# A change to a kernel

A Trainium2 kernel in raw Bass. Each change is traced through the code before it is run; then its result is given, and at the end why.

## The inputs

The reference program's inputs, by name, type and shape:

~~~text
x: float32 [8, 128, 512]
ctx_4096: float32 [8, 128, 512]
mask_BxSxS2_bk0: bool [8, 128, 128]
mask_BxSxS2_ff0: float32 [8, 128, 128]
L0_xattn_position_bias: float32 [32, 128, 128]
L0_xattn_ln_weight: float32 [512]
L0_xattn_w_q: float32 [4096, 512]
L0_xattn_w_k: float32 [4096, 512]
L0_xattn_w_v: float32 [4096, 512]
L0_xattn_w_out: float32 [512, 4096]
L0_ffn_W_org: float32 [512, 512]
L0_ffn_lora_down: float32 [8, 512, 64]
L0_ffn_lora_up: float32 [8, 64, 512]
L0_ffn_lora_keys: float32 [8, 128]
L0_ffn_Wq: float32 [128, 512]
L1_xattn_Wq: float32 [512, 512]
L1_xattn_Wk: float32 [512, 128]
L1_xattn_Wv: float32 [512, 128]
L1_xattn_Wo: float32 [512, 512]
L1_ffn_Wq: float32 [64, 512]
L1_ffn_Wr: float32 [48, 64]
L1_ffn_aux_keys: float32 [128, 64]
L1_ffn_aux_values: float32 [128, 512]
L1_ffn_Wvd: float32 [32, 512]
L1_ffn_Wvu: float32 [512, 32]
L1_ffn_Wu1: float32 [128, 512]
L1_ffn_bu1: float32 [128]
L1_ffn_Wu2: float32 [1, 128]
L1_ffn_bu2: float32 [1]
L1_ffn_gate_w1: float32 []
L1_ffn_gate_bias: float32 []
L1_ffn_log_rel: float32 [128]
L2_xattn_conv_w: float32 [1, 2, 7]
L2_xattn_bn_gamma: float32 [1]
L2_xattn_bn_beta: float32 [1]
L2_ffn_W_base: float32 [512, 512]
L2_ffn_b_base: float32 [512]
L2_ffn_W_router: float32 [8, 512]
L2_ffn_lora_A: float32 [8, 16, 512]
L2_ffn_lora_B: float32 [8, 512, 16]
L3_xattn_wq: float32 [512, 4096]
L3_xattn_wk: float32 [512, 1024]
L3_xattn_wv: float32 [512, 1024]
L3_xattn_wo: float32 [4096, 512]
L3_ffn_route_w: float32 [8, 512]
L3_ffn_A: float32 [8, 16, 512]
L3_ffn_Bw: float32 [8, 512, 16]
~~~

## The kernel

This version passes the check below. Parts that the changes do not touch are left out, as marked.

~~~python
import numpy as np
import concourse.bass as bass
from concourse import mybir
from contextlib import ExitStack
F32 = mybir.dt.float32
F32R = mybir.dt.float32r
U8 = mybir.dt.uint8
ALU = mybir.AluOpType
ACT = mybir.ActivationFunctionType
AX = mybir.AxisListType
P = 128
B = 8
D = 512
DC = D // P
T = B * P
# ... lines 16 to 31 left out
class Core:
# ... lines 33 to 45 left out
        self.psum = ctx.enter_context(nc.psum_tensor("bank", [P, 8, 512], F32))
        self.bank = [self.psum[:, n, :] for n in range(8)]
# ... lines 48 to 60 left out
    def hold_first(self, ctx):
        self.cin = self.pair(ctx, "ctx", [P, DC, T])
# ... lines 63 to 80 left out
def norm_stage(core, xn, xt, loads, act_first=None, pool_then=None, act_then=None, dve_then=None, banks=B,
               pe_first=None, pe_then=None):
# ... lines 83 to 160 left out
class Handover:
    def __init__(self, core, sem, xn, xt, bank_of, split=True):
        self.core, self.xn, self.xt, self.bank_of = core, xn, xt, bank_of
        self.copied = sem("copied")
        self.ring = xn.shape[1]
# ... lines 166 to 168 left out
        core = self.core
# ... lines 170 to 175 left out
        core = self.core
# ... lines 177 to 180 left out
        core = self.core
# ... lines 182 to 189 left out
    def scale(self, act, b):
        core = self.core
        act.wait_ge(self.shift_done, b + 1)
        if b >= self.ring:
            act.wait_ge(core.xt_full, B * self.n + b - self.ring + 1)
        act.activation(self.xn[:, b % self.ring, :], core.x[:, b, :], ACT.Identity, bias=self.shift[:, b:b + 1],
                       scale=core.rstd[:, b:b + 1]).then_inc(core.xn_done, 1)
    def turn(self, pe, b):
        core = self.core
        pe.wait_ge(core.xn_done, B * self.n + b + 1)
        for c in range(DC):
            mm = pe.transpose(self.bank_of(b)[:, c * P:(c + 1) * P], self.xn[:, b % self.ring, c * P:(c + 1) * P],
# ... lines 202 to 204 left out
        core = self.core
# ... lines 206 to 211 left out
        core = self.core
# ... lines 213 to 223 left out
class L0Ffn:
    RING = (0, 1, 4, 5)
    def __init__(self, core, dram, ctx):
        E, R, EC = 8, 64, 4
        self.core, self.dram, self.E, self.R, self.EC = core, dram, E, R, EC
# ... lines 229 to 233 left out
        self.w_q = pair("w_q", [P, DC, P])
# ... lines 235 to 254 left out
        self.pieces = [("L0f_wq", self.w_q, 0, DC, P)]
# ... lines 256 to 263 left out
        _, w, first, chunks, _ = self.pieces[n]
        return w[s][:, first:first + chunks, :]
    def load(self, sp, n):
        name, w, first, chunks, width = self.pieces[n]
# ... lines 268 to 296 left out
    def tensor(self, pe, added, first_added):
        core, bank, xt, h, ring = self.core, self.core.bank, self.xt, self.h, self.RING
        w_q, w_down, w_org, w_up = self.w_q, self.w_down, self.w_org, self.w_up
        def query_half(half):
            pe.wait_ge(core.xt_copied, B * self.norm.n + (half + 1) * BH)
            for c in range(DC):
                mm = product(pe, bank[2 + half][:, :], [w_q[s][:, c, :] for s in range(2)],
                             [xt[s][:, c, half * HALF:(half + 1) * HALF] for s in range(2)], c == 0, c == DC - 1)
            mm.then_inc(self.query_full, 1)
        def low_rank(n):
            j, half = n // 2, n % 2
            wait(pe, self.ring_drained, n - 3)
            for c in range(DC):
                mm = product(pe, bank[ring[n % 4]][:, :], [w_down[s][:, c, j * P:(j + 1) * P] for s in range(2)],
# ... lines 311 to 333 left out
        for b in range(B):
            part = slice(b * P, (b + 1) * P)
            wait(pe, self.ring_drained, 8 + b - 3)
            for c in range(DC):
                product(pe, bank[ring[b % 4]][:, :], [xt[s][:, c, part] for s in range(2)],
# ... lines 339 to 341 left out
            for j in range(self.EC):
                mm = product(pe, bank[ring[b % 4]][:, :], [h[s][:, j, part] for s in range(2)],
                             [w_up[s][:, j, :] for s in range(2)], False, j == self.EC - 1)
            mm.then_inc(self.ring_full, 1)
    def vector(self, dve, between):
        core, x, bank, h, ring = self.core, self.core.x, self.core.bank, self.h, self.RING
# ... lines 348 to 367 left out
        for n in range(8):
            j, half = n // 2, n % 2
            dve.wait_ge(self.ring_full, n + 1)
            dve.tensor_tensor(h[0][:, j, half * HALF:(half + 1) * HALF].rearrange("p (b t) -> p b t", b=BH),
                              bank[ring[n % 4]][:, :].rearrange("p (b t) -> p b t", b=BH),
# ... lines 373 to 375 left out
            for y in range(BH):
                b = half * BH + y
                last = dve.scalar_tensor_tensor(
                    h[1][:, j, b * P:(b + 1) * P], bank[ring[n % 4]][:, y * P:(y + 1) * P], coef_t[:, j, b:b + 1],
                    as_f32(h[0][:, j, b * P:(b + 1) * P]), ALU.mult, ALU.subtract)
            last.then_inc(self.ring_drained, 1)
        for b in range(B):
            dve.wait_ge(self.ring_full, 8 + b + 1)
            dve.tensor_tensor(x[:, b, :], x[:, b, :], bank[ring[b % 4]][:, :], ALU.add).then_inc(self.ring_drained, 1)
# ... lines 385 to 387 left out
def l0_layer(core, dram):
    nc, x, bank = core.nc, core.x, core.bank
    core.norms += 1
    core.powers += 1
    with ExitStack() as ctx:
# ... lines 393 to 397 left out
        qin = pair("qin", [P, DC, T])
        cin = core.cin
# ... lines 400 to 444 left out
        def ring_at(t, what):
            first = isinstance(t, int) and t == 0
            return PER * t + OFFSET[what] + (8 if first and what == "qk1" else 0)
# ... lines 448 to 460 left out
        with nc.Block() as block:
# ... lines 462 to 597 left out
            def _(pe):
                def project(at, bk, w, n_w, src, n):
                    wait(pe, ring_drained, at - 3)
                    part = slice(n * HALF, (n + 1) * HALF)
                    for c in range(DC):
                        mm = product(pe, bank[bk][:, :], [w[s][:, n_w, c, :] for s in range(2)],
                                     [src[s][:, c, part] for s in range(2)], c == 0, c == DC - 1)
                    mm.then_inc(ring_full, 1)
                def value_bank(at, bk, m):
                    wait(pe, ring_drained, at - 3)
                    for b in (2 * m, 2 * m + 1):
                        for c in range(DC):
                            mm = product(pe, bank[bk][:, (b % 2) * 2 * P:(b % 2 + 1) * 2 * P],
                                         [cin[s][:, c, b * P:(b + 1) * P] for s in range(2)],
# ... lines 612 to 624 left out
                def scores(h, needed):
                    pe.wait_ge(ring_drained, needed)
# ... lines 627 to 657 left out
                def step(t, j, at, project_next, weigh_last):
                    h = 4 * t + j
                    v = v_a if j in (1, 2) else v_b
                    w = w_qk[(j + 1) % 2]
                    scores(h, own_qk(t, j) + 4)
                    if weigh_last:
                        transpose_probs(h - 1, (j + 1) % 2)
                    if project_next:
                        project(at, 0, w, 0, qin, 0)
                    if weigh_last:
                        weigh_values(h - 1, v, (j + 1) % 2)
                    if project_next:
                        project(at + 1, 1, w, 0, qin, 1)
                        project(at + 2, 2, w, 1, cin, 0)
                        project(at + 3, 3, w, 1, cin, 1)
                pe.wait_ge(k0_ready, 1)
                for c in range(DC):
                    pe.wait_ge(ctx_lo, c + 1)
                    for n in range(2):
                        part = slice(n * HALF, (n + 1) * HALF)
                        mm = product(pe, bank[n][:, :], [w_qk[0][s][:, 1, c, :] for s in range(2)],
                                     [cin[s][:, c, part] for s in range(2)], c == 0, c == DC - 1)
# ... lines 680 to 692 left out
                project(6, 2, w_qk[0], 0, qin, 0)
# ... lines 694 to 696 left out
                project(7, 3, w_qk[0], 0, qin, 1)
                def turn(t, first, last):
                    pe.wait_ge(qk_ready[1], 2 * t + 1)
                    step(t, 0, ring_at(t, "qk1"), True, not first)
# ... lines 701 to 703 left out
                    step(t, 1, ring_at(t, "qk2"), True, True)
                    project_v(2 * t + 1, ring_at(t, "v_b"))
                    pe.wait_ge(qk_ready[1], 2 * t + 2)
                    step(t, 2, ring_at(t, "qk3"), True, True)
# ... lines 708 to 710 left out
                    step(t, 3, ring_at(t, "qk0"), not last, True)
# ... lines 712 to 754 left out
            def _(act):
# ... lines 756 to 780 left out
                def high_x(b):
                    act.wait_ge(core.xt_full, b + 1)
                    act.activation(qin[0][:, :, b * P:(b + 1) * P],
# ... lines 784 to 787 left out
                for c in range(DC):
                    act.wait_ge(ctx_loaded[c], 16)
                    act.activation(cin[0][:, c, :], ctx_raw[:, c, :], ACT.Copy).then_inc(ctx_hi, 1)
# ... lines 791 to 857 left out
            def _(dve):
# ... lines 859 to 877 left out
                def drain(at, bk, dst):
                    dve.wait_ge(ring_full, at + 1)
                    dve.tensor_copy(dst, bank[bk][:, :].rearrange("p (b n) -> p b n", b=dst.shape[1])
                                    if len(dst.shape) == 3 else bank[bk][:, :]).then_inc(ring_drained, 1)
                def drain_half(at, bk, dst, n):
                    drain(at, bk, dst[:, n * HALF:(n + 1) * HALF])
# ... lines 884 to 921 left out
                def step(t, j, at, drain_next, weigh_last):
                    h = 4 * t + j
                    add_bias(h, j % 2)
                    if weigh_last:
                        copy_probs(h - 1)
                    if drain_next:
                        drain_half(at, 0, q, 0)
                    if weigh_last:
                        heads_low(h - 1, (j + 1) % 2)
                    if drain_next:
                        drain_half(at + 1, 1, q, 1)
                    normalise(h, j % 2)
                    if drain_next:
                        drain_half(at + 2, 2, k, 0)
                        drain_half(at + 3, 3, k, 1)
# ... lines 937 to 944 left out
                def values_and_rank(at, v, i, drains):
                    for m in range(4):
                        if drains:
                            drain(at + m, m, v[:, 2 * m:2 * m + 2, :])
# ... lines 949 to 953 left out
                for c in range(DC):
                    dve.wait_ge(ctx_hi, c + 1)
                    dve.tensor_tensor(cin[1][:, c, :], ctx_raw[:, c, :], as_f32(cin[0][:, c, :]), ALU.subtract
# ... lines 957 to 974 left out
                for m in range(3):
                    drain(2 + m, (2 + m) % 4, v_a[:, 2 * m:2 * m + 2, :])
                def low_x(b):
                    dve.wait_ge(xt_hi, b + 1)
                    dve.tensor_tensor(qin[1][:, :, b * P:(b + 1) * P],
                                      bank[4 + b % BH][:, :].rearrange("p (c t) -> p c t", c=DC),
                                      as_f32(qin[0][:, :, b * P:(b + 1) * P]), ALU.subtract).then_inc(core.xt_copied, 1)
                for b in range(BH):
                    low_x(b)
                drain(5, 1, v_a[:, 6:8, :])
# ... lines 985 to 995 left out
                def turn(t, first, last):
                    step(t, 0, ring_at(t, "qk1"), True, not first)
                    add_and_rank(ring_at(t, "out_b"), 2 * t, not first)
                    step(t, 1, ring_at(t, "qk2"), True, True)
                    values_and_rank(ring_at(t, "v_b"), v_b, 2 * t, True)
                    step(t, 2, ring_at(t, "qk3"), True, True)
# ... lines 1002 to 1007 left out
                    step(t, 3, ring_at(t, "qk0"), True, True)
# ... lines 1009 to 1047 left out
def l1_attention(core, dram):
    nc, x, bank, psum = core.nc, core.x, core.bank, core.psum
    KV, G, HD = L1_GROUPS, L1_QUERIES, L1_DIM
    ROWS, COLS = 64, 32
    ROW_TILES, COL_TILES = P // ROWS, P // COLS
    UNITS = B * G
# ... lines 1054 to 1058 left out
    with ExitStack() as ctx:
# ... lines 1060 to 1063 left out
        w_q, w_o = pair("w_q", [P, DC, D]), pair("w_o", [P, G, D])
        raw = sb("raw", [P, DC, D])
        raw_loaded, w_hi, w_ready = sem("raw_loaded"), sem("w_hi"), sem("w_ready")
        q = core.cin
# ... lines 1068 to 1074 left out
        probs_t = [sb(f"probs_t{n}", [P, KV, G, P]) for n in range(2)]
        probs = [sb(f"probs{n}", [P, KV, P]) for n in range(2)]
        ot, inv = sb("ot", [P, 2, G, P]), sb("inv", [P, G * KV])
        a, at = sb("a", [P, G, KV, HD]), pair("at", [P, G, P])
# ... lines 1079 to 1093 left out
        with nc.Block() as block:
# ... lines 1095 to 1101 left out
            def _(pool):
# ... lines 1103 to 1118 left out
                split_low(0, w_q)
# ... lines 1120 to 1131 left out
            def _(pe):
                def from_context(n, done):
                    for half in range(2):
                        for c in range(DC):
                            mm = product(pe, bank[2 * n + half][:, :], [w_kv[s][:, c, n * P:(n + 1) * P] for s in range(2)],
                                         [core.cin[s][:, c, half_of(half)] for s in range(2)], c == 0, c == DC - 1)
# ... lines 1138 to 1156 left out
                for half in range(2):
                    pe.wait_ge(core.xt_copied, B * n_norm + (half + 1) * BH)
                    for g in range(G):
                        for c in range(DC):
                            mm = product(pe, q_bank(half, g)[:, :], [w_q[s][:, c, g * P:(g + 1) * P] for s in range(2)],
                                         [xt[s][:, c, half_of(half)] for s in range(2)], c == 0, c == DC - 1)
                        mm.then_inc(q_full, 1)
                pe.wait_ge(q_done, G)
# ... lines 1165 to 1170 left out
                def scores(u):
                    b, g = u // G, u % G
# ... lines 1173 to 1187 left out
                def weigh_values(b, h):
                    pe.wait_ge(t_done, G * b + G)
                    wait(pe, at_done if h == 0 else o_done, b)
                    for j in range(COL_TILES):
                        n = COL_TILES * h + j
                        mm = pe.matmul(bank[6 + h][j * COLS:(j + 1) * COLS, :].rearrange("p (g t) -> p g t", g=G),
                                       v[:, b, n, :], probs_t[b % 2][:, n, :, :], start=True, stop=True)
                    mm.then_inc(pv_full, 1)
                def turn_back(b):
                    pe.wait_ge(ot_done, b + 1)
                    for g in range(G):
# ... lines 1199 to 1202 left out
                def transpose_result(b):
                    pe.wait_ge(a_done, b + 1)
                    for g in range(G):
# ... lines 1206 to 1208 left out
                def project_out(b, part):
                    pe.wait_ge(at_done, b + 1)
                    for g in range(2 * part, 2 * part + 2):
                        mm = product(pe, bank[7][:, :], [at[s][:, g, :] for s in range(2)],
                                     [w_o[s][:, g, :] for s in range(2)], g == 0, g == G - 1)
                    if part == 1:
                        mm.then_inc(o_full, 1)
                pe.wait_ge(q_done, 2 * G)
# ... lines 1217 to 1221 left out
                for u in range(2, UNITS + 6):
                    b, phase = (u - 6) // G, (u - 6) % G
# ... lines 1224 to 1241 left out
            def _(act):
                act.wait_ge(raw_loaded, 16)
                act.activation(w_q[0][:, :, :], raw[:, :, :], ACT.Copy).then_inc(w_hi, 1)
# ... lines 1245 to 1258 left out
                for half in range(2):
# ... lines 1260 to 1262 left out
                    for g in range(G):
                        act.wait_ge(q_full, half * G + g + 1)
                        act.activation(q[0][:, g, half_of(half)], q_bank(half, g)[:, :], ACT.Copy, scale=SCALE
                                       ).then_inc(q_hi, 1)
                def copy_probs(u):
                    b, g = u // G, u % G
# ... lines 1269 to 1272 left out
                def copy_values(b):
                    act.wait_ge(pv_full, 2 * b + 2)
                    wait(act, n_full, b)
                    act.activation(ot[:, :, :, :], psum[:, 6:8, :].rearrange("p h (g t) -> p h g t", g=G), ACT.Copy
                                   ).then_inc(ot_done, 1)
                def result_high(b):
                    act.wait_ge(at_full, b + 1)
                    wait(act, o_full, b)
                    act.activation(at[0][:, :, :], bank[6][:, :].rearrange("p (g t) -> p g t", g=G), ACT.Copy
                                   ).then_inc(at_hi, 1)
                for u in range(UNITS + 4):
# ... lines 1284 to 1287 left out
                    if u >= 5 and (u - 5) % G == 0:
                        copy_values((u - 5) // G)
                    if 1 <= u <= UNITS:
                        copy_probs(u - 1)
                    if u >= 6 and (u - 6) % G == 0:
                        result_high((u - 6) // G)
            @block.vector
            def _(dve):
# ... lines 1296 to 1313 left out
                for half in range(2):
                    for g in range(G):
                        dve.wait_ge(q_hi, half * G + g + 1)
# ... lines 1317 to 1332 left out
                def divide(b):
# ... lines 1334 to 1338 left out
                    dve.tensor_tensor(a[:, :, :, :].rearrange("p g n d -> p (g n) d"), back[:, :, 0:HD],
                                      inv[:, :].rearrange("p (r o) -> p r o", o=1).to_broadcast([P, G * KV, HD]), ALU.mult
                                      ).then_inc(a_done, 1)
                def result_low(b):
                    dve.wait_ge(at_hi, b + 1)
                    dve.tensor_tensor(at[1][:, :, :], bank[6][:, :].rearrange("p (g t) -> p g t", g=G),
# ... lines 1345 to 1353 left out
                for u in range(UNITS + 6):
                    if u < UNITS:
                        shift(u)
                    b, phase = (u - 6) // G, (u - 6) % G
# ... lines 1358 to 1366 left out
class KeysAhead:
    def __init__(self, core, dram, kept, ctx):
        self.core, self.dram = core, dram
# ... lines 1370 to 1372 left out
        self.cin = core.pair(ctx, "kv_ctx", [P, DC, T])
# ... lines 1374 to 1377 left out
        self.full, self.drained = core.sem("kv_full"), core.sem("kv_drained")
        self.units = [(DC + i, j) for i in range(KV_PIECES) for j in range(4)]
        self.units += [(DC + KV_PIECES + i, j) for i in range(KV_PIECES) for j in range(B)]
# ... lines 1381 to 1385 left out
    def ends(self, item):
        return sum(1 for i, _ in self.units if i <= item)
    def flat_raw(self, i):
        return self.raw[i % 2][:, :, :].rearrange("p c d -> p (c d)")
    def target(self, i, s):
        if i < DC:
            return self.cin[s][:, i, :]
        return self.w[i % 2][s][:, :, :].rearrange("p c d -> p (c d)")
    def load(self, sp, i):
        wait(sp, self.ready, i - 1)
        if i < DC:
            sp.dma_start(self.flat_raw(i), self.dram["ctx_t"][:, i, :]).then_inc(self.loaded[i % 2], 16)
        else:
            sp.dma_start(self.raw[i % 2][:, :, :], self.dram["L3_kv"][i - DC, :, :, :]).then_inc(self.loaded[i % 2], 16)
    def high(self, act, i):
        act.wait_ge(self.loaded[i % 2], 16 * (i // 2 + 1))
        if i >= DC + 2:
            act.wait_ge(self.full, self.ends(i - 2))
        act.activation(self.target(i, 0), self.flat_raw(i), ACT.Copy).then_inc(self.hi, 1)
    def low(self, pool, i):
# ... lines 1406 to 1415 stand in the diff
                if item < DC + KV_PIECES:
                    head, half = j // 2, slice((j % 2) * HALF, (j % 2 + 1) * HALF)
                    mm = product(pe, out[:, :], [w[s][:, c, head * P:(head + 1) * P] for s in range(2)],
                                 [cin[s][:, c, half] for s in range(2)], c == 0, c == DC - 1)
                else:
                    mm = product(pe, out[:, 0:2 * P], [cin[s][:, c, j * P:(j + 1) * P] for s in range(2)],
# ... lines 1422 to 1431 stand in the diff
                act.activation(self.keys[:, 2 * (item - DC) + j // 2, half], out[:, :], ACT.Copy).then_inc(self.drained, 1)
            else:
                i = item - DC - KV_PIECES
                act.activation(self.values[:, 2 * i:2 * i + 2, j, :], out[:, 0:2 * P].rearrange("p (g d) -> p g d", g=2),
                               ACT.Copy).then_inc(self.drained, 1)
        self.copied += count
    def key_part(self, u):
        return self.keys[:, u // 2, (u % 2) * HALF:(u % 2 + 1) * HALF]
    def rotate(self, dve, count):
        for u in range(self.turned, self.turned + count):
            part, cross = self.key_part(u), self.cross[u % 2][:, :]
            if u == 0:
                dve.wait_ge(self.rope_loaded, 16)
            dve.wait_ge(self.drained, u + 1)
            wait(dve, self.k_joined, u - 1)
            sine_products(dve, self.rope, part, cross).then_inc(self.sines, 1)
            dve.wait_ge(self.sines, u + 1)
            cosine_product(dve, self.rope, part, part).then_inc(self.cosines, 1)
        self.turned += count
    def join(self, pool, count):
        for u in range(self.joined, self.joined + count):
# ... lines 1453 to 1455 left out
        self.joined += count
# ... lines 1457 to 1463 left out
def cosine_product(dve, rope, src, dst):
    return dve.tensor_tensor(by_batch(dst), by_batch(src), rope[:, 0:1, :].to_broadcast([P, BH, P]), ALU.mult)
def l1_ffn(core, dram, ahead):
    nc, x, bank = core.nc, core.x, core.bank
    BOT, RD, SLOTS, TOPK, VB = 64, 48, P, 8, 32
# ... lines 1469 to 1471 left out
    with ExitStack() as ctx:
# ... lines 1473 to 1475 left out
        w_q, w_r, keys = sb("w_q", [P, DC, BOT]), sb("w_r", [BOT, RD]), sb("keys", [BOT, SLOTS])
# ... lines 1477 to 1490 left out
        names = (("L1f_wq", w_q), ("L1f_wr", w_r), ("L1f_keys", keys), ("L1f_values", values), ("L1f_wvd", w_vd),
# ... lines 1492 to 1512 left out
        with nc.Block() as block:
# ... lines 1514 to 1527 left out
            def _(pe):
                pe.wait_ge(loaded, 16 * len(names))
                for half in range(2):
                    part = slice(half * HALF, (half + 1) * HALF)
                    for c in range(DC):
                        mm = product(pe, bank[half][0:BOT, :], [w_q[:, c, :]], [xt[:, c, part]], c == 0, c == DC - 1)
# ... lines 1534 to 1567 left out
                ahead.multiply(pe, 2)
# ... lines 1569 to 1574 left out
                ring = (2, 3, 4, 5)
                for b in range(B):
# ... lines 1577 to 1579 left out
                    product(pe, bank[ring[b % 4]][:, :], [attn_t[:, b * P:(b + 1) * P]], [table[:, :]], True, True
                            ).then_inc(aux_full, 1)
            @block.scalar
            def _(act):
# ... lines 1584 to 1624 left out
                ahead.drain(act, 2)
# ... lines 1626 to 1699 left out
def l2_attention(core, dram, ahead):
    nc, x, bank = core.nc, core.x, core.bank
# ... lines 1702 to 1705 left out
    with ExitStack() as ctx:
# ... lines 1707 to 1721 left out
        def keys_before(act):
            ahead.drain(act, 2)
            ahead.high(act, 6)
            ahead.drain(act, 1)
        norm_stage(core, xn, xt, loads, banks=6, pe_first=lambda pe: ahead.multiply(pe, 3), act_first=keys_before,
                   pool_then=lambda pool: ahead.low(pool, 6))
        step = sem("step")
# ... lines 1729 to 1737 left out
        with nc.Block() as block:
# ... lines 1739 to 1767 left out
            def _(pe):
                ahead.multiply(pe, 7)
# ... lines 1770 to 1775 left out
                ahead.multiply(pe, 3)
# ... lines 1777 to 1789 left out
                ahead.multiply(pe, 2)
# ... lines 1791 to 1796 left out
                ahead.multiply(pe, 4)
            @block.scalar
            def _(act):
                for k, (t, done, count) in enumerate(((fc, fc_done, CRUCIAL), (fo, fo_done, OTHERS))):
                    for c in range(DC - k * BY_DVE):
                        act.wait_ge(done, c + 1)
                        wait(act, means_done, k * DC + c)
                        for b in range(B):
                            last = act.activation(bank[4 + b // BH][:, (b % BH) * P:(b % BH + 1) * P],
                                                  t[:, c, b * P:(b + 1) * P], ACT.Copy, scale=1.0 / count,
                                                  accum_out=stat[:, c, 2 + k, b:b + 1])
                        last.then_inc(means_done, 1)
                        if (k, c) == (0, 1):
                            ahead.drain(act, 2)
                        if (k, c) == (0, 2):
                            ahead.drain(act, 1)
                            ahead.high(act, 7)
                        if (k, c) == (1, 0):
                            ahead.drain(act, 2)
                ahead.drain(act, 2)
                ahead.high(act, 8)
                ahead.drain(act, 3)
# ... lines 1819 to 1826 left out
                ahead.drain(act, 1)
                ahead.high(act, 9)
                ahead.drain(act, 5)
            @block.vector
            def _(dve):
                steps = [0]
                def mark(instruction):
                    steps[0] += 1
                    instruction.then_inc(step, 1)
                def settle():
                    dve.wait_ge(step, steps[0])
# ... lines 1838 to 1906 left out
def routed_ffn(core, dram, name, top_k, softmax, base, scaling, out=None, ahead=None):
    nc, x, bank = core.nc, core.x, core.bank
    E, R = 8, 16
    with ExitStack() as ctx:
# ... lines 1911 to 1915 left out
        before = sb("before", [P, 1, E, E])
# ... lines 1917 to 1927 left out
        if ahead:
            norm_stage(core, xn, xt, loads, banks=6, pe_first=lambda pe: ahead.multiply(pe, 3),
                       act_first=lambda act: ahead.drain(act, 3))
        else:
            norm_stage(core, xn, xt, loads)
        a_full, a_read, step, exp_in, exp_out = sem("a_full"), sem("a_read"), sem("step"), sem("exp_in"), sem("exp_out")
# ... lines 1934 to 1939 left out
        with nc.Block() as block:
# ... lines 1941 to 1967 left out
            def _(pe):
# ... lines 1969 to 1980 left out
                if ahead:
                    ahead.multiply(pe, 7)
# ... lines 1983 to 2001 left out
                if ahead:
                    ahead.multiply(pe, 3)
            @block.scalar
            def _(act):
# ... lines 2006 to 2010 left out
                if ahead:
                    ahead.drain(act, 5)
                    ahead.drain(act, 2)
# ... lines 2014 to 2016 left out
                if ahead:
                    ahead.drain(act, 3)
            @block.vector
            def _(dve):
                steps = [0]
                def then(instruction):
                    steps[0] += 1
                    instruction.then_inc(step, 1)
                    dve.wait_ge(step, steps[0])
                over_e = lambda t: t[:, :].rearrange("p (b o) -> p b o", o=1).to_broadcast([P, B, E])
                if ahead:
                    ahead.rotate(dve, 2)
# ... lines 2029 to 2041 left out
                dve.tensor_tensor(wide[:, :, :, :], other, own, ALU.is_gt).then_inc(step, 1)
                dve.tensor_tensor(wide2[:, :, :, :], other, own, ALU.is_equal).then_inc(step, 1)
                steps[0] += 2
                dve.wait_ge(step, steps[0])
# ... lines 2046 to 2063 left out
                if ahead:
                    ahead.rotate(dve, 4)
                if base:
                    dve.wait_ge(biased, B)
                for b in range(B):
                    if ahead and b >= 3:
                        ahead.rotate(dve, 1)
# ... lines 2071 to 2077 left out
class L3Ffn:
# ... lines 2079 to 2082 left out
    def __init__(self, core, dram, ctx, out):
        E, R = self.E, self.R
        self.core, self.dram, self.out = core, dram, out
# ... lines 2086 to 2089 left out
        self.before, self.p = sb("before", [P, 1, E, E]), sb("p", [P, B, E])
# ... lines 2091 to 2095 left out
        self.a_full, self.step, self.h_done = sem("a_full"), sem("step"), sem("h_done")
        self.t_full, self.t_done, self.o_full, self.o_read = sem("t_full"), sem("t_done"), sem("o_full"), sem("o_read")
        self.stored = sem("stored")
    def columns(self, first, count, part):
        bank = self.core.bank[self.A_BANKS[first]]
        width, at = P + self.E, first % BH % 3
        return bank[:, at * width:(at + count) * width].rearrange("p (b m) -> p b m", b=count)[:, :, part]
# ... lines 2103 to 2111 left out
        E, before = self.E, self.before
# ... lines 2113 to 2137 left out
    def vector(self, dve):
        core, x, E, R = self.core, self.core.x, self.E, self.R
        p, wide, wide2, step = self.p, self.wide, self.wide2, self.step
        steps = [0]
        def then(instruction):
            steps[0] += 1
            instruction.then_inc(step, 1)
            dve.wait_ge(step, steps[0])
        def route(half):
# ... lines 2147 to 2149 left out
            for first, count in ((half * BH, 3), (half * BH + 3, 1)):
                mm = dve.tensor_copy(p[:, first:first + count, :], self.columns(first, count, logits))
# ... lines 2152 to 2175 left out
def l3_layer(core, dram, ahead, out):
    nc, x, bank = core.nc, core.x, core.bank
    GROUPS, G = 8, 4
    HP = P // 2
    SCALE = 1.0 / float(np.sqrt(P))
    with ExitStack() as ctx:
# ... lines 2182 to 2188 left out
        w_q = [pair("w_q0", [P, 2, DC, P]), w_q1]
        with ExitStack() as later:
            ffn = L3Ffn(core, dram, later, out)
        qin, raw = pair("qin", [P, DC, T]), sb("raw", [P, 2, DC, P])
# ... lines 2193 to 2197 left out
        def first_high(act):
            ahead.drain(act, 3)
            act.wait_ge(raw_loaded, 16)
            act.activation(w_q[0][0][:, :, :, :], raw_q[:, :, :, :], ACT.Copy).then_inc(raw_hi, 1)
            ahead.high(act, 11)
        def first_low(pool):
            pool.wait_ge(raw_hi, 1)
            pool.tensor_tensor(w_q[0][1][:, :, :, :], raw_q[:, :, :, :], as_f32(w_q[0][0][:, :, :, :]), ALU.subtract
                               ).then_inc(raw_ready, 1)
            ahead.low(pool, 11)
        with ExitStack() as ctx1:
            xn = core.sb(ctx1, "l3x_xn", [P, B, D])
            norm_stage(core, xn, qin, first_loads, first_high, first_low, banks=6,
                       pe_first=lambda pe: ahead.multiply(pe, 3))
        ffn.norm.claim()
        v, cross = sb("v", [P, B, P]), [sb("cross0", [P, HALF]), sb("cross1", [P, HALF])]
        q = [sb("q0", [P, T]), sb("q1", [P, T])]
        top, row_sum, inv_sum = sb("top", [P, B]), sb("row_sum", [P, B]), sb("inv_sum", [P, B])
        mask_loaded = sem("mask_loaded")
        ring_full, ring_drained = sem("ring_full"), sem("ring_drained")
        rotated = sem("rotated")
        scores_full, scores_read, top_ready = sem("scores_full"), sem("scores_read"), sem("top_ready")
        exp_done, inv_done, probs_ready = sem("exp_done"), sem("inv_done"), sem("probs_ready")
        t_full, t_act, t_dve = sem("t_full"), sem("t_act"), sem("t_dve")
        v_ready = sem("v_ready")
        h_full, h_hi, h_drained = sem("h_full"), sem("h_hi"), sem("h_drained")
        N = GROUPS
        PER = 24
        OFFSET = {"q1": 0, "out23a": 2, "q2": 6, "out23b": 8, "q3": 12, "out01a": 14, "q0": 18, "out01b": 20}
        MISSING = {"q1": 8, "q2": 4}
        def ring_at(g, what):
            first = isinstance(g, int) and g == 0
            return 2 + PER * g - 8 + OFFSET[what] + (MISSING.get(what, 0) if first else 0)
# ... lines 2231 to 2236 stand in the diff
            return 2 + 4 * g + ({"o01": 0, "o23": 1} if last else {"q01": 0, "o01": 1, "q23": 2, "o23": 3})[what]
        def keys_of(g, tokens):
            if isinstance(g, int):
                return keys[:, g, tokens]
            return keys[:, bass.ds(g, 1), tokens].rearrange("p o t -> p (o t)")
        def turns(body, eng):
            body(0, True, False)
            with eng.Fori(1, N - 1) as g:
                body(g, False, False)
            body(N - 1, False, True)
        with nc.Block() as block:
            @block.sync
            def _(sp):
                def load_q(n, turn):
                    sp.wait_ge(raw_ready, turn)
                    sp.dma_start(raw_q[:, :, :, :], dram["L3_q"][n, :, :, :, :]).then_inc(raw_loaded, 16)
                def load_o(u, turn):
                    sp.wait_ge(raw_ready, turn)
# ... lines 2255 to 2269 left out
            def _(pool):
                flat = lambda t: t[:, :, :].rearrange("p a b -> p (a b)")
                flat4 = lambda t: t[:, :, :, :].rearrange("p a b c -> p (a b c)")
                def split_low(item, w):
                    f = flat4 if len(w[0].shape) == 4 else flat
                    pool.wait_ge(raw_hi, item + 1)
                    pool.tensor_tensor(f(w[1]), flat4(raw), as_f32(f(w[0])), ALU.subtract).then_inc(raw_ready, 1)
                def rotate_both(ring, dst):
                    for n in range(2):
                        part = slice(n * HALF, (n + 1) * HALF)
                        pool.wait_ge(ring_drained, ring + n + 1)
                        pool.tensor_tensor(dst[:, part], dst[:, part], cross[n][:, :], ALU.add).then_inc(rotated, 1)
                rotate_both(0, q[0])
                ahead.join(pool, 2)
                split_low(1, w_q[1])
                def turn(g, first, last):
                    if first:
                        ahead.join(pool, 1)
                    rotate_both(ring_at(g, "q1"), q[1])
                    if first:
                        ahead.join(pool, 2)
                    if not last:
                        split_low(raw_at(g, "q01"), w_q[0])
                    rotate_both(ring_at(g, "q2"), q[0])
                    split_low(raw_at(g, "o01", last), w_o)
                    rotate_both(ring_at(g, "q3"), q[1])
                    if not last:
                        split_low(raw_at(g, "q23"), w_q[1])
                        rotate_both(ring_at(g, "q0"), q[0])
                    split_low(raw_at(g, "o23", last), w_q[0] if last else w_o)
# ... lines 2300 to 2304 left out
            def _(pe):
                def project(n, at, bk, w, n_w, src):
                    wait(pe, ring_drained, at + n - 3)
                    part = slice(n * HALF, (n + 1) * HALF)
                    for c in range(DC):
                        mm = product(pe, bank[bk + n][:, :], [w[s][:, n_w, c, :] for s in range(2)],
                                     [src[s][:, c, part] for s in range(2)], c == 0, c == DC - 1)
                    mm.then_inc(ring_full, 1)
                def project_both(at, bk, w, n_w, src):
                    project(0, at, bk, w, n_w, src)
                    project(1, at, bk, w, n_w, src)
                def scores(g, h, j, needed):
                    pe.wait_ge(rotated, needed)
# ... lines 2318 to 2332 left out
                def weigh_values(h):
                    for half in range(2):
                        pe.wait_ge((t_act, t_dve)[half], h + 1)
                        for y in range(BH):
                            b = half * BH + y
                            mm = product(pe, bank[6 + half][:, y * P:(y + 1) * P], [v[:, b, :]], [probs_t[:, b, :]],
                                         True, True)
                        mm.then_inc(h_full, 1)
                def project_out(u, s, item, at, batches, first_bank):
                    pe.wait_ge(raw_ready, item + 1)
                    pe.wait_ge(h_drained, 4 * u + 4)
                    for n, b in enumerate(batches):
                        wait(pe, ring_drained, at + n - 3)
                        for j in range(2):
                            mm = product(pe, bank[(first_bank + n) % 4][:, :],
                                         [heads[s][t][:, j, b * P:(b + 1) * P] for t in range(2)],
                                         [w_o[t][:, j, :] for t in range(2)], j == 0, j == 1)
                        mm.then_inc(ring_full, 1)
                pe.wait_ge(raw_ready, 1)
                project_both(0, 0, w_q[0], 0, qin)
                ahead.multiply(pe, 5)
                pe.wait_ge(ahead.k_joined, 11)
                def step(g, j, needed, at, bk, w, n_w, project_next, weigh_last):
                    h = G * g + j
                    scores(g, h, j, needed)
                    if weigh_last:
                        transpose_probs(h - 1, j + 3)
                    if project_next:
                        project(0, at, bk, w, n_w, qin)
                    if j == 1:
                        pe.wait_ge(v_ready, g + 1)
                    if weigh_last:
                        weigh_values(h - 1)
                    if project_next:
                        project(1, at, bk, w, n_w, qin)
                def turn(g, first, last):
# ... lines 2369 to 2381 stand in the diff
                    if first:
                        pe.wait_ge(ahead.k_joined, 2 * GROUPS)
                    if not last:
                        pe.wait_ge(raw_ready, raw_at(g, "q01") + 1)
                    step(g, 3, rope_at(g, "q3") + 2, ring_at(g, "q0"), 0, w_q[0], 0, not last, True)
                    project_out(2 * g, 0, o01, ring_at(g, "out01b") - (2 if last else 0), range(BH, B), 0 if last else 2)
                w_last = [w[:, :, :, :].rearrange("p j c m -> p j (c m)") for w in w_q[0]]
                def out_of_head(b, j):
                    for s in range(2):
                        for t in range(2 - s):
                            mm = pe.matmul(bank[b % 3][:, :], heads[1][s][:, j, b * P:(b + 1) * P], w_last[t][:, j, :],
                                           start=(j, s, t) == (0, 0, 0), stop=(j, s) == (1, 1))
                    return mm
                def first_share(b):
                    pe.wait_ge(ring_drained, (OUT_LAST + b + 1) if b < 3 else (FINAL + b - 2))
                    out_of_head(b, 0)
                def last_share(b):
                    pe.wait_ge(h_drained, 2 * LAST + b // BH + 1)
                    out_of_head(b, 1).then_inc(ring_full, 1)
# ... lines 2401 to 2434 left out
            def _(act):
# ... lines 2436 to 2441 left out
                def split_high(item, src, w, free):
                    act.wait_ge(raw_loaded, 16 * (item + 1))
                    wait(act, ring_full, free)
                    sl = tuple(slice(None) for _ in w[0].shape)
                    act.activation(w[0][sl], src, ACT.Copy).then_inc(raw_hi, 1)
                def copy_probs(h):
                    act.wait_ge(t_full, 2 * h + 1)
                    act.activation(probs_t[:, 0:BH, :], bank[6][:, :].rearrange("p (b n) -> p b n", b=BH), ACT.Copy
                                   ).then_inc(t_act, 1)
                def heads_high(h, j):
                    for half in range(2):
                        act.wait_ge(h_full, 2 * h + half + 1)
                        act.activation(heads[j // 2][0][:, j % 2, half * HALF:(half + 1) * HALF], bank[6 + half][:, :],
                                       ACT.Copy).then_inc(h_hi, 1)
                ahead.drain(act, 5)
                split_high(1, raw_q[:, :, :, :], w_q[1], 0)
                def turn(g, first, last):
                    h = G * g
                    if not first:
# ... lines 2461 to 2467 stand in the diff
                        heads_high(h - 1, 3)
                    act.activation(v[:, :, :], values[:, g, :, :] if isinstance(g, int) else
                                   values[:, bass.ds(g, 1), :, :].rearrange("p o b d -> p (o b) d"), ACT.Copy
                                   ).then_inc(v_ready, 1)
                    if not last:
                        split_high(raw_at(g, "q01"), raw_q[:, :, :, :], w_q[0], ring_at(g, "q1") + 2)
# ... lines 2474 to 2479 stand in the diff
                    heads_high(h + 1, 1)
                    if last:
                        split_high(raw_at(g, "o23", last), raw_q[:, :, :, :], w_q[0], ring_at(g, "q1") + 2)
                    copy_probs(h + 2)
                    exps(h + 3, 3)
                    heads_high(h + 2, 2)
                    if not last:
                        split_high(raw_at(g, "q23"), raw_q[:, :, :, :], w_q[1], ring_at(g, "q3") + 2)
                        split_high(raw_at(g, "o23", last), raw_o, w_o, ring_at(g, "out01b") + 4)
                turns(turn, act)
                copy_probs(LAST)
                heads_high(LAST, 3)
                norm = ffn.norm
                norm.scale(act, 0)
                for b in range(B):
                    if b + 1 < B:
                        norm.scale(act, b + 1)
                    norm.copy(act, b)
                ffn.copy(act, 0)
                ffn.copy(act, 1)
            @block.vector
            def _(dve):
# ... lines 2502 to 2520 left out
                def rotate(n, ring, at, bk, dst, free):
                    dve.wait_ge(ring_full, ring + n + 1)
                    wait(dve, scores_full, free)
                    wait(dve, rotated, at + n - 1)
                    sine_products(dve, rope, bank[bk + n][:, :], cross[n][:, :])
                    cosine_product(dve, rope, bank[bk + n][:, :], dst[:, n * HALF:(n + 1) * HALF]
                                   ).then_inc(ring_drained, 1)
                def copy_probs(h):
                    dve.wait_ge(t_full, 2 * h + 2)
                    dve.tensor_copy(probs_t[:, BH:B, :], bank[7][:, :].rearrange("p (b n) -> p b n", b=BH)
                                    ).then_inc(t_dve, 1)
                def heads_low(h, j):
                    for half in range(2):
                        part = slice(half * HALF, (half + 1) * HALF)
                        hi, lo = heads[j // 2]
                        dve.wait_ge(h_hi, 2 * h + half + 1)
                        dve.tensor_tensor(lo[:, j % 2, part], bank[6 + half][:, :], as_f32(hi[:, j % 2, part]),
                                          ALU.subtract).then_inc(h_drained, 1)
                def add_out(at, batches, first_bank):
                    for n, b in enumerate(batches):
                        dve.wait_ge(ring_full, at + n + 1)
                        dve.tensor_tensor(x[:, b, :], x[:, b, :], bank[(first_bank + n) % 4][:, :], ALU.add
                                          ).then_inc(ring_drained, 1)
                for n in range(2):
                    rotate(n, 0, 0, 0, q[0], 0)
                ahead.rotate(dve, 2)
                dve.wait_ge(mask_loaded, 16)
                def step(h, j, ring, at, bk, rotate_next, weigh_last):
                    dst = q[(j + 1) % 2]
                    mask_scores(h, j)
                    if weigh_last:
                        copy_probs(h - 1)
                    else:
                        ahead.rotate(dve, 1)
                    if rotate_next:
                        rotate(0, ring, at, bk, dst, 2 * h)
                    if weigh_last:
                        heads_low(h - 1, (j + 3) % 4)
                    if rotate_next:
                        rotate(1, ring, at, bk, dst, 2 * h)
                    normalise(h, j)
                def turn(g, first, last):
                    step(G * g, 0, ring_at(g, "q1"), rope_at(g, "q1"), 2, True, not first)
                    if first:
                        ahead.rotate(dve, 2)
                        dve.wait_ge(ahead.k_joined, 2 * GROUPS)
                    else:
                        add_out(ring_at(g, "out23a"), range(BH), 0)
                    step(G * g + 1, 1, ring_at(g, "q2"), rope_at(g, "q2"), 0, True, True)
                    if not first:
                        add_out(ring_at(g, "out23b"), range(BH, B), 2)
                    step(G * g + 2, 2, ring_at(g, "q3"), rope_at(g, "q3"), 2, True, True)
                    add_out(ring_at(g, "out01a"), range(BH), 0)
                    step(G * g + 3, 3, ring_at(g, "q0"), rope_at(g, "q0"), 0, not last, True)
                    add_out(ring_at(g, "out01b") - (2 if last else 0), range(BH, B), 0 if last else 2)
                turns(turn, dve)
                copy_probs(LAST)
                heads_low(LAST, 3)
                for b in range(B):
                    dve.wait_ge(ring_full, FINAL + b + 1)
                    dve.tensor_tensor(x[:, b, :], x[:, b, :], bank[b % 3][:, :], ALU.add).then_inc(ring_drained, 1)
                    dve.wait_ge(ring_drained, FINAL + b + 1)
                    ffn.norm.spread(dve, b)
                ffn.vector(dve)
def build(nc, dram, out):
    ctx = ExitStack()
    with ctx:
        core = Core(nc, ctx)
        with ExitStack() as early:
            core.hold_first(early)
            core.hold_kv(early)
# ... lines 2592 to 2663 left out
~~~

## The check

Each version is built for the chip and then run in the instruction-level simulator with its race detector on. The run must end, and the outputs must be finite and agree with the reference within bounds. A version can fail by a data race, a semaphore race, a deadlock, NaN or inf, wrong values, a read of memory that it has not written, or a refusal by the build. The simulator fills memory that was never written with NaN and refuses most reads of bytes that still belong to an earlier tile. The race detector takes semaphore waits and drains, with what follows from them, as order. Queue order serves between TensorE's matmuls and transposes, except in the row-tile case below; on another engine it does not order a compute instruction's write after an earlier compute instruction's read, whatever the distance. It also counts as data races, when nothing orders them, two engines on one PSUM bank and 32-partition quadrant, reads included; two matmuls from different row tiles of one tiling mode into one bank and quadrant; and two Pool instructions in which different Q7 cores both read or both write the same 16 partitions, the cores being counted from each operand's start partition. A wait on an engine's compute instruction covers its earlier compute instructions. Most reads of SBUF or PSUM bytes last written under another tensor's name are refused, padding included.

## Change 1, to the kernel above

~~~diff
--- before.py
+++ after.py
@@ -1406,10 +1406,10 @@
         pool.wait_ge(self.hi, i + 1)
         pool.tensor_tensor(self.target(i, 1), self.flat_raw(i), as_f32(self.target(i, 0)), ALU.subtract
                            ).then_inc(self.ready, 1)
-    def multiply(self, pe, count):
+    def multiply(self, pe, count, first_bank=6):
         for u in range(self.made, self.made + count):
             item, j = self.units[u]
-            out, w, cin = self.core.bank[6 + u % 2], self.w[item % 2], self.cin
+            out, w, cin = self.core.bank[first_bank + u % 2], self.w[item % 2], self.cin
             pe.wait_ge(self.ready, item + 1)
             wait(pe, self.drained, u - 1)
             for c in range(DC):
@@ -1422,10 +1422,10 @@
                                  [w[s][:, c, :] for s in range(2)], c == 0, c == DC - 1)
             mm.then_inc(self.full, 1)
         self.made += count
-    def drain(self, act, count):
+    def drain(self, act, count, first_bank=6):
         for u in range(self.copied, self.copied + count):
             item, j = self.units[u]
-            out = self.core.bank[6 + u % 2]
+            out = self.core.bank[first_bank + u % 2]
             act.wait_ge(self.full, u + 1)
             if item < DC + KV_PIECES:
                 half = slice((j % 2) * HALF, (j % 2 + 1) * HALF)
@@ -2231,6 +2231,7 @@
         OUT_LAST = ring_at(N - 1, "q0")
         FINAL = OUT_LAST + 4
         LAST = G * N - 1
+        LATE = 2
         def rope_at(g, what):
             return 2 + 8 * g + {"q1": 0, "q2": 2, "q3": 4, "q0": 6}[what]
         def raw_at(g, what, last=False):
@@ -2369,13 +2370,16 @@
                     o01 = raw_at(g, "o01", last)
                     step(g, 0, rope_at(g, "q1"), ring_at(g, "q1"), 2, w_q[0], 1, True, not first)
                     if first:
-                        ahead.multiply(pe, 6)
-                        pe.wait_ge(ahead.drained, len(ahead.units))
+                        ahead.multiply(pe, 4)
+                        pe.wait_ge(ahead.drained, len(ahead.units) - LATE)
                     else:
                         project_out(2 * g - 1, 1, raw_at(g - 1, "o23"), ring_at(g, "out23a"), range(BH), 0)
                     pe.wait_ge(raw_ready, 2 if first else raw_at(g - 1, "q23") + 1)
                     step(g, 1, rope_at(g, "q1") + 2, ring_at(g, "q2"), 0, w_q[1], 0, True, True)
-                    if not first:
+                    if first:
+                        ahead.multiply(pe, LATE, 2)
+                        pe.wait_ge(ahead.drained, len(ahead.units))
+                    else:
                         project_out(2 * g - 1, 1, raw_at(g - 1, "o23"), ring_at(g, "out23b"), range(BH, B), 2)
                     step(g, 2, rope_at(g, "q2") + 2, ring_at(g, "q3"), 2, w_q[1], 1, True, True)
                     project_out(2 * g, 0, o01, ring_at(g, "out01a"), range(BH), 0)
@@ -2461,7 +2465,7 @@
                         copy_probs(h - 1)
                     exps(h, 0)
                     if first:
-                        ahead.drain(act, 6)
+                        ahead.drain(act, 4)
                         act.wait_ge(ahead.k_joined, 2 * GROUPS)
                     if not first:
                         wait(act, ring_full, ring_at(g - 1, "out01b") + 4)
@@ -2474,6 +2478,8 @@
                     copy_probs(h)
                     exps(h + 1, 1)
                     heads_high(h, 0)
+                    if first:
+                        ahead.drain(act, LATE, 2)
                     split_high(raw_at(g, "o01", last), raw_o, w_o, 0 if first else ring_at(g, "out23b") + 4)
                     copy_probs(h + 1)
                     exps(h + 2, 2)
~~~

### Trace

1. Diff, in order.
 - `multiply` gains `first_bank=6`, so its PSUM output bank becomes `first_bank + u % 2`.
 - `drain` gains the same argument for its read.
 - `LATE = 2` is added in `l3_layer`.
 - PE, turn 0: 4 units instead of 6 after step 0, and the wait on `ahead.drained` falls by 2. After step 1, `multiply(pe, LATE, 2)` is added with the full wait.
 - ACT, turn 0: `drain(act, 4)` after `exps(h, 0)`, and `drain(act, LATE, 2)` after `heads_high(h, 0)`, before the split of `o01`.

2. Count of units. `k_joined` ends at 2*GROUPS = 16 with four key units per piece, so KV_PIECES = 4: 16 key units and 4*8 = 32 value units, 48 in all. Multiplies: 2, 3, 7+3+2+4, 3+7+3, 3, 5 = 42, then 4 + 2 = 48. Drains: 2, 3, 16, 13, 3, 5 = 42, then 4 + 2. The late units are 46 and 47: item 11, j = 6 and 7, in banks 2+0 and 2+1. Both sides compute banks 2 and 3, so producer and consumer agree.

3. Does unit 46 overwrite bank 2 before DVE has rotated q1 from it? `ring_at(0,"q1")` = 2-8+0+8 = 2, so ring slots 2 and 3 are in banks 2 and 3. `multiply` has no ring wait. Step 1 opens with `pe.wait_ge(rotated, needed)`, needed = 2+0+2 = 4. Pool raises `rotated` to 4 only after `pool.wait_ge(ring_drained, ring + n + 1)` at 3 and 4. Those increments ride on `cosine_product`, which follows the sine reads on DVE. Both reads are done, and the detector lets a wait on an engine's compute instruction cover its earlier compute instructions. Closed.

4. Does q3 overwrite banks 2 and 3 before ACT drains? `ring_at(0,"q3")` = 6, and `project` waits for ring_drained 3 and 4. PE also executes `pe.wait_ge(ahead.drained, len(ahead.units))` = 48 first. DVE touches banks 2 and 3 again only after ring_full 7 and 8. Meanwhile its q2 rotations use banks 0 and 1. No two engines meet there. Later turns never take this branch.

5. Banks 6 and 7. Step 1 transposes head 0 there. PE first waits for drained 46, which covers every unit placed in 6 and 7. The last pair, 44 and 45, is evacuated. Closed by `len(ahead.units) - LATE`.

6. Could the waits form a cycle? PE step 1 issues scores 1, transposes 0, waits v_ready 1, and weighs head 0. ACT reaches v_ready after drain 46 and k_joined 16. The joins need only key units, drained to 16 long before. ACT then needs ring_full 4 (q1, step 0), t_full 1, scores 1 by way of the masking, and h_full 1 and 2, all issued by PE before the late units. Next it waits full 47 and 48. PE issues those and then waits for drained 48. The printed waits contain no cycle. The thresholds in `exps` are left out.

7. Do later reads of the values see units 46 and 47? They write `values[:, 6:8, j, :]`. Turn 0 copies group 0 and needs neither. Group 6 is read at g = 6. ACT's later `copy_probs(1)` waits on transposes issued behind PE's drained-48 wait, so the ACT write is ordered before the read.

8. SBUF operands of the late units. They read `cin[s][:, c, j * P:(j + 1) * P]`, both halves of the pair, all c, columns 768 to 1023, and w[1]. Does any tensor of this layer share these bytes? The code before the change waited for drained 48 before step 1, so every write downstream of weigh_values(0) followed the last read of `kv_ctx`. The change removes that guard for `heads_high(0,0)`, `heads_low(0)` and `copy_probs(0)`. It also lets ACT's v copy run after only 46 units.

9. Can the layer fit without sharing? Sizes per partition in KiB, 4-byte elements. x 16, keys 32, values 32, qin pair 32, w_q0 8, w_q1 8, raw 4, v 4, cross 4, q 8, probs_t 4, heads two pairs of [P,2,T] 32, w_o pair 8: 192, with probs, mask and rope still unlisted. Adding `kv_ctx`, a pair of [P,4,T], 32, gives 224 before ahead's own w, raw and cross. The Trainium skill's SBUF page gives about 208 KiB usable on this chip. At least 16 KiB of `kv_ctx` must therefore lie under something of this layer, even if all other ahead scratch is shared.

10. Which tensors? The sharers must be ones first written late. w_o is written by `split_high(o01)`, which stays behind the late drain. `heads` is 32 KiB, exactly the size of `kv_ctx`, and its first write formerly stood behind drained 48. ACT and DVE both wait for `ahead.k_joined` before those writes although neither reads keys, which fits reuse of ahead's scratch. w_o (8) with heads[1] (16) alone could cover 16 KiB, and those stay safe. Adding the tensors in use together at unit 46, each counted whole: 16+32+32+32+32 (kv_ctx) + w[1] 8 + w_q0 8 + w_q1 8 + raw 4 + v 4 + cross 4 + q 8 + probs_t 4 + heads[0] 16 = 208, with probs and the small tensors on top. A layout keeping all of these tensors whole and apart has no room; heads[0]'s unwritten j = 1 parts (8) and the columns of `kv_ctx` that units 46 and 47 do not read (24) give slack. The allocating lines are left out, so the exact overlay stays unproved.

11. Consequence where heads[0] lies on `kv_ctx`. PE weighs head 0, h_full rises to 1 and 2, then it projects and issues units 46 and 47, reading every c of `kv_ctx`. ACT, released by h_full, writes `heads[0][0][:, 0, ...]`; DVE then writes the low part. PE waits for neither h_hi nor h_drained before the late units, and ACT waits for `full` only after `heads_high`. The write and the read are unordered on every schedule. Whether the bytes also change early depends on timing; the missing order does not.

12. Weighing. Banks, counts and wait cycles close, the riskiest new bank access being unit 46 in bank 2, held by `rotated` 4. The weak place is the operand lifetime of `kv_ctx`: its last reads now come after head 0's results are stored, and the space sum leaves little room for these to be separate bytes. The forecast is a data race in SBUF between PE's late reads and the heads writes, with a pass remaining possible because the layout is not printed.

Verdict before the run: it fails with a data race (chance of passing: 38 in 100).

### Result

The version failed with a data race.

~~~text
RaceCondition: Single-core race (core 0)
WRITE(l3x_heads01_hi) without proper synchronization with prior op READ(kv_ctx_hi) which is PE instruction #6850, but this WRITE is only synchronized with PE instructions through #6837.
Prior Instruction I-9099 :  PE Matmult wait:S[kv_drained]>=45 out=[dt.float32@bank_set+1024:[[4096, 128], [1, 256]]] in=[dt.float32r@kv_w1_hi_set:[[1024, 128], [1, 256]], dt.float32r@kv_ctx_hi_set+768:[[4096, 128], [1, 128]]] start_tensor_calc=True stop_tensor_calc=False tile_size=(128, 128) tile_position=(0, 0) 
Current Instruction I-10388 : ACT Activation wait:S[l3x_h_full]>=2 out=[dt.float32r@l3x_heads01_hi_set+512:[[2048, 128], [1, 512]]] in=[dt.float32@bank_set+3584:[[4096, 128], [1, 512]], 0, 1, 0] func=ActivationFunctionType.Copy  update:S[l3x_h_hi]++1
~~~

## Trying a fix

Step 11 found it: `l3x_heads01_hi` lies on `kv_ctx_hi`. `kv_drained` 45 marks unit 46's read; the write is half 1 of `heads_high(0, 0)`, behind only `h_full` 2. Draining first orders ACT behind `full` 48, and `heads_low(0)` through `h_hi`.

~~~diff
--- before.py
+++ after.py
@@ -2478,7 +2478,7 @@
                     copy_probs(h)
                     exps(h + 1, 1)
-                    heads_high(h, 0)
                     if first:
                         ahead.drain(act, LATE, 2)
+                    heads_high(h, 0)
                     split_high(raw_at(g, "o01", last), raw_o, w_o, 0 if first else ring_at(g, "out23b") + 4)
                     copy_probs(h + 1)
~~~

ACT's wait for `full` 48 now covers every late PE read before either heads half is written. PE needs no `h_hi` or `h_drained` before units 46 and 47, since `weigh_values(0)` needs only the copies already made, so the printed waits form no cycle. Left-out lines of `exps` and `mask_scores` remain a risk: head 1's buffers, or `probs_t`, might also share late operands. A pass is likelier than not. Chance of passing: 83 in 100.

The patched version passed the check.

The run confirms that draining before `heads_high(h, 0)` removes the reported race and closes no cycle; the patched version was not run on a chip. The patch cures the fault: units 46 and 47 keep their later place in banks 2 and 3. It gives up overlap of those units with the storing of head 0's results. "PE needs no `h_hi` or `h_drained`" also rested on left-out lines of `scores` and `transpose_probs`.

## Why change 1 failed

The rule, from the stated check, is that across engines only waits and drains, with what follows from them, give order. The original kernel was protected by its full `ahead.drained` wait before step 1. The Trainium skill's architecture overview calls unsynchronized access to the same memory a real hazard, so a chip could multiply stored head values as context. No chip run shows it.

The trace in hindsight. The forecast was right for the right cause. Step 11 decided it: PE waits for neither `h_hi` nor `h_drained` before the late units, and ACT reaches its late drain only after `heads_high`.

Step 12 is false in "its last reads now come after head 0's results are stored". The reads are issued behind the products that raise `h_full`, but nothing orders them with the stores, as step 11 itself says. The other counts hold: 42 + 4 + 2 = 48 units, 192 KiB, and 208 KiB for the tensors that step 10 lists at unit 46.

Step 10's "neither reads keys" is too wide: DVE reads parts of `keys` in `ahead.rotate`, though only before its wait for `k_joined` 16. Steps 10 and 11 rested on the omitted allocation, inferred from space; the message settles that `l3x_heads01_hi` shares bytes with `kv_ctx_hi`. Step 8 also suspected the copies into `v` and `probs_t`. In the patched version `v_ready` puts the copy into `v` before the late reads, and the waits of `weigh_values` on `t_act` and `t_dve` do the same for the copies of head 0 into `probs_t`. Shared bytes would then have been refused as last written under another name. That version passed, so neither copy was a fault.

To carry over. When work is moved later past a wait that covered all of it, list its SBUF inputs as well as its PSUM banks. Check each later tensor that could reuse those bytes, and which wait or drain holds its first write behind the moved reads, using a space sum where the layout is not printed.
